# Value projection packed into 128-row slabs over all batches, with probability chunks placed at matching partitions and a zeroed fourth row group

A Trainium2 kernel in Tile, reviewed for correctness before it was run.

## The reference

~~~python
import numpy as np
import jax
import jax.numpy as jnp
def _softmax(x, axis=-1):
    return jax.nn.softmax(x, axis=axis)
def _gelu(x):
    return jax.nn.gelu(x, approximate=True)
def _silu(x):
    return jax.nn.silu(x)
def _sigmoid(x):
    return jax.nn.sigmoid(x)
def _layernorm(x, axis=-1, eps=1e-05):
    m = jnp.mean(x, axis=axis, keepdims=True)
    v = jnp.var(x, axis=axis, keepdims=True)
    return (x - m) / jnp.sqrt(v + eps)
def _scatter_add(tgt, idx, src, axis=0):
    return tgt.at[idx].add(src)
def _segment_sum(src, seg, n):
    return jax.ops.segment_sum(src, seg, n)
kernel_name = 'mk_xattn_seq_d1_seqx_r2_da25b8'
def setup_inputs(seed: int=0):
    np.random.seed(seed)
    _w = jnp.asarray
    def _rec_inputs():
        import jax
        import jax.numpy as jnp
        _rk = jax.random.key(seed)
        x = -0.0002928 + 1 * jax.random.normal(jax.random.fold_in(_rk, 1), (4, 2048, 512), jnp.float32)
        _lenS = 2048 - jax.random.randint(jax.random.fold_in(_rk, 7), (4,), 0, max(1, 2048 // 4) + 1, jnp.int32)
        _lenS2 = 77 - jax.random.randint(jax.random.fold_in(_rk, 8), (4,), 0, max(1, 77 // 4) + 1, jnp.int32)
        _ctx_1024P = jax.random.normal(jax.random.fold_in(_rk, 11), (4, 16, 512), jnp.float32)
        _ctx_1024c = jax.random.dirichlet(jax.random.fold_in(_rk, 511), 0.3 * jnp.ones((16,), jnp.float32), (4, 77))
        _ctx_1024t = jnp.einsum('bsk,bkd->bsd', _ctx_1024c, _ctx_1024P)
        _ctx_1024t = _ctx_1024t * jax.lax.rsqrt(jnp.mean(jnp.square(_ctx_1024t)) + 1e-12) * 0.953939
        ctx_1024 = -1.39393e-06 + 0.999914 * (_ctx_1024t + 0.3 * jax.random.normal(jax.random.fold_in(_rk, 611), (4, 77, 512), jnp.float32))
        _validS = jnp.arange(2048)[None, :] < _lenS[:, None]
        _validS2 = jnp.arange(77)[None, :] < _lenS2[:, None]
        _causal = jnp.tril(jnp.ones((2048, 2048), dtype=bool))
        mask_BxSxS2_bk1 = jnp.broadcast_to(_validS2[:, None, :], (4, 2048, 77))
        return (x, ctx_1024, mask_BxSxS2_bk1)
    x, ctx_1024, mask_BxSxS2_bk1 = _rec_inputs()
    def _L0_xattn_setup():
        import jax, jax.numpy as jnp
        import numpy as np
        B, S, D, H = (2, 1024, 512, 16)
        HD = D // H
        EPS = 1e-05
        key = jax.random.key(seed)
        ks = jax.random.split(key, 9)
        q = jax.random.normal(ks[0], (B, S, D), dtype=jnp.float32)
        k = jax.random.normal(ks[1], (B, S, D), dtype=jnp.float32)
        v = jax.random.normal(ks[2], (B, S, D), dtype=jnp.float32)
        sc = 1.0 / np.sqrt(D)
        wq = jax.random.normal(ks[3], (D, D), dtype=jnp.float32) * sc
        wk = jax.random.normal(ks[4], (D, D), dtype=jnp.float32) * sc
        wv = jax.random.normal(ks[5], (D, D), dtype=jnp.float32) * sc
        wo = jax.random.normal(ks[6], (D, D), dtype=jnp.float32) * sc
        gamma = jnp.ones((D,), dtype=jnp.float32)
        beta = jnp.zeros((D,), dtype=jnp.float32)
        causal = ~jnp.tril(jnp.ones((S, S), dtype=bool))
        mask = jnp.broadcast_to(causal, (B, S, S))
        return {'q': q, 'k': k, 'v': v, 'wq': wq, 'wk': wk, 'wv': wv, 'wo': wo, 'gamma': gamma, 'beta': beta, 'mask': mask}
    _L0_xattn_all = _L0_xattn_setup()
    _L0_xattn_in = {k: v for k, v in _L0_xattn_all.items() if k in ('wq', 'wk', 'wv', 'wo', 'gamma', 'beta')}
    del _L0_xattn_all
    return {'x': x, 'ctx_1024': ctx_1024, 'mask_BxSxS2_bk1': mask_BxSxS2_bk1, 'L0_xattn_wq': _L0_xattn_in['wq'], 'L0_xattn_wk': _L0_xattn_in['wk'], 'L0_xattn_wv': _L0_xattn_in['wv'], 'L0_xattn_wo': _L0_xattn_in['wo'], 'L0_xattn_gamma': _L0_xattn_in['gamma'], 'L0_xattn_beta': _L0_xattn_in['beta']}
def reference(x, ctx_1024, mask_BxSxS2_bk1, L0_xattn_wq, L0_xattn_wk, L0_xattn_wv, L0_xattn_wo, L0_xattn_gamma, L0_xattn_beta):
    import jax
    import jax.numpy as jnp
    def _L0_xattn_ref(q, k, v, wq, wk, wv, wo, gamma, beta, mask):
        import jax, jax.numpy as jnp
        import numpy as np
        B, S, D, H = (2, 1024, 512, 16)
        HD = D // H
        EPS = 1e-05
        Bq, Lq, _ = q.shape
        Lk = k.shape[1]
        qs = (q @ wq).reshape(Bq, Lq, H, HD).transpose(0, 2, 1, 3)
        ks_ = (k @ wk).reshape(Bq, Lk, H, HD).transpose(0, 2, 1, 3)
        vs = (v @ wv).reshape(Bq, Lk, H, HD).transpose(0, 2, 1, 3)
        scores = jnp.einsum('bhqd,bhkd->bhqk', qs, ks_) / jnp.sqrt(jnp.float32(HD))
        scores = jnp.where(mask[:, None, :, :], -jnp.inf, scores)
        attn_w = jax.nn.softmax(scores, axis=-1)
        attn = jnp.einsum('bhqk,bhkd->bhqd', attn_w, vs)
        attn = attn.transpose(0, 2, 1, 3).reshape(Bq, Lq, H * HD)
        out = attn @ wo + q
        mu = jnp.mean(out, axis=-1, keepdims=True)
        var = jnp.mean((out - mu) ** 2, axis=-1, keepdims=True)
        return (out - mu) / jnp.sqrt(var + EPS) * gamma + beta
    x = _L0_xattn_ref(x, ctx_1024, ctx_1024, L0_xattn_wq, L0_xattn_wk, L0_xattn_wv, L0_xattn_wo, L0_xattn_gamma, L0_xattn_beta, mask_BxSxS2_bk1)
    return x
_drawn_inputs = setup_inputs
def setup_inputs(seed=0):
    import zlib
    import numpy as np
    out = dict(_drawn_inputs(seed))
    spreads = {'L0_xattn_gamma': (1.0, 0.2), 'L0_xattn_beta': (0.0, 0.1)}
    factors = {}
    for name, (base, spread) in spreads.items():
        noise = np.random.default_rng([zlib.crc32(name.encode()), seed]).standard_normal(out[name].shape)
        drawn = base * np.exp(spread * noise) if base else spread * noise
        out[name] = jnp.asarray(drawn.astype(out[name].dtype))
    for name, factor in factors.items():
        out[name] = (out[name] * factor).astype(out[name].dtype)
    return out
~~~

## The kernel before

This version passed the check below.

~~~python
import contextlib
from contextlib import ExitStack
import concourse.bass as bass
import concourse.tile as tile
from concourse import mybir
from concourse._compat import with_exitstack
F32 = mybir.dt.float32
F32R = mybir.dt.float32r
BF16 = mybir.dt.bfloat16
U8 = mybir.dt.uint8
AF = mybir.ActivationFunctionType
ALU = mybir.AluOpType
AX = mybir.AxisListType
PSUM = bass.MemoryType.PSUM
P = 128
D = 512
H = 16
HD = 32
NK = 77
TAIL_K = 19
NK2 = NK + TAIL_K
NP = H // 2
PW = 160
GH = 4
NG = H // GH
HEADS = [GH * g + j for j in range(GH) for g in range(NG)]
NC_D = D // P
BLK = 256
GRP = 2 * BLK
MASKED = -3.0e38
EPS = 1.0e-5
WARM = 10
NPB = 3
KSCALE = 1.0 / HD**0.5
LATE = 48
CUT = 27
ORDER = """
S54 i31 O49 x50 T54.0 T54.3 e54.0 T54.2 T54.1 e54.3 q58 S55 +49 k47 j31 x51 Q59 t53 e54.1 T55.1 P26.4s e54.2 T55.2
P26.6s P26.9g s49 V25 P26.1s k46 T55.0 x52 u49 e55.2 P26.8s q59 T55.3 P26.5s P26.7g S56 a25.0 r54 P26.10s y49 e55.1
Q63 P26.11s T56.1 n54 T56.0 P26.3s a25.1 e55.0 b25.0 b25.1 f47 t54 e55.3 S57 O51 q63 e56.0 r55 T56.3 n55 w47 T56.2
e56.3 x53 T57.0 T57.1 S58 e57.0 f46 T57.3 O48 t55 e56.2 T57.2 P27.4s e57.1 P27.5g z49 P26.0s P27.10g +51 Q61 w46
e56.1 P26.2g T58.3 P27.6s P27.3g +48 P27.7g P27.8a r56 s48 n56 e57.3 Q62 T58.0 x54 P27.0s s51 e58.0 P27.2s u48 T58.2
w49 T58.1 e58.3 Q60 q61 y48 e57.2 x55 t56 P27.9s e58.2 P27.11s S59 q60 P27.1s r57 q62 V26 n57 e58.1 T59.3 T59.1 r58
X50 T59.0 a26.0 n58 T59.2 e59.0 t57 S60 e59.1 O50 b26.0 P28.3g P28.8s z48 P28.9g a26.1 P28.6s e59.2 T60.1 P28.0g w48
T60.3 P28.2g P28.4s T60.0 e59.3 P28.10s V27 b26.1 P28.11s s50 O52 r59 a27.1 y50 e60.1 T60.2 n59 t58 a27.0 e60.2 S61
b27.1 u50 t59 e60.3 X53 u51 T61.1 P29.10s O53 e60.0 P29.11g b27.0 P28.5s P29.2g T61.0 x56 P28.7a P29.9g +52 P28.1s
e61.1 T61.3 P29.6s x57 S62 s53 P29.7s e61.0 P29.5s O55 T61.2 P29.0s r60 y53 e61.2 P29.3s x58 x59 T62.2 n60 T62.0
P29.1s e61.3 T62.3 S63 T62.1 u53 P29.8a t60 V28 e62.3 P29.4g x60 x61 z50 X54 r61 w50 +55 e62.2 n61 T63.1 X56 T63.0
a28.1 O54 e62.0 s52 t61 u52 e63.1 b28.1 x62 x63 P30.8g P30.7s V29 a28.0 y52 P30.2g P30.10a P30.4s b28.0 P30.0g P30.6s
P30.5a y51 P30.3g O56 z53 P30.11g P30.1s e62.1 T63.2 P30.9g z52 a29.0 r62 a29.1 z51 X57 e63.0 T63.3 n62 w51 w52 s54
O57 e63.2 b29.1 h63.0 b29.0 m63.0 e63.3 t62 u54 V30 h63.1 U62.8s s56 m63.1 U62.9s s57 O59 a30.0 U62.0s u56 U62.4a t63
w53 a30.1 U62.5g U62.2s y54 U63.0a U63.11g U62.10s y56 U62.1g O58 U62.11s U63.1a s55 u57 U63.4s U62.6a U62.7s b30.1
U63.10g z54 U62.3s U63.8a U63.9g b30.0 X60 U63.6g U63.5a U63.7s y55 O61 w54 +59 u55 U63.2s +58 U63.3s z55 y57 w55 O60
s58 s59 u58 +61 u59 s61 W62 y58 W63 c62 s60 u61 X62 c63 d62 u60 d63 O62 y61 y60 z57 y59 X63 z56 z58 O63 z59 z60 s62
w60 z61 s63 u62 w61 w58 w59 y62 w57 u63 w56 y63 z62 z63 w62 w63
"""
@with_exitstack
def xattn_layernorm(
    ctx: ExitStack,
    tc: tile.TileContext,
    x: bass.AP,
    xT: bass.AP,
    xT0: bass.AP,
    ctxT: bass.AP,
    mask: bass.AP,
    wq: bass.AP,
    wk: bass.AP,
    wv: bass.AP,
    wo: bass.AP,
    gamma: bass.AP,
    beta: bass.AP,
    out: bass.AP,
):
    nc = tc.nc
    NB = mask.shape[0]
    TPB = mask.shape[2]
    NT = NB * TPB
    NBLK = NT // 2
    ctx.enter_context(tc.manual_schedule())
    const = ctx.enter_context(tc.tile_pool(name="const", bufs=1))
    sb = ctx.enter_context(tc.tile_pool(name="sb", bufs=2))
    ps = ctx.enter_context(tc.tile_pool(name="ps", bufs=8, space=PSUM))
    def bank(name):
        return ps.tile([P, 512], F32, tag="mm", name=name)
    const.tile([P, 96], F32, name="pad")
    wqh = const.tile([P, NC_D, D], F32R, name="wqh")
    wql = const.tile([P, NC_D, D], F32R, name="wql")
    woh = const.tile([P, NC_D, D], F32R, name="woh")
    wol = const.tile([P, NC_D, D], F32R, name="wol")
    kct = const.tile([P, NG, NB, NK2], F32, name="kct")
    vsb = const.tile([NK2, NB, D], F32, name="vsb")
    gam = const.tile([P, D], F32, name="gam")
    bet = const.tile([P, D], F32, name="bet")
    small = const.tile([P, 128], F32, name="small")
    ident = const.tile([P, D // 2], F32, name="ident")
    warm = ident.bitcast(BF16)
    ident = ident[:, :P]
    mhalf, mneg, gates = small[:, 0:2], small[:, 2:4], small[:, 4:5]
    pbuf = [const.tile([P, NP, PW], F32, name=f"pbuf{i}") for i in range(NPB)]
    vm = small[:NK2, 64:128].rearrange("p (a r) -> p a r", a=2)
    stage_a = sb.tile([P, 2, NC_D, D], F32, tag="PT", name="stage_a")
    stage_b = sb.tile([P, 2, NC_D, D], F32, tag="PT", name="stage_b")
    ctx_f = sb.tile([P, NC_D, NB, NK2], F32, tag="B", name="ctx_f")
    ctx_h = sb.tile([P, NC_D, NB, NK2], F32R, tag="B", name="ctx_h")
    wvh = [sb.tile([P, D], F32R, tag="o", bufs=8, name=f"wvh{c}") for c in range(NC_D)]
    wv2 = [sb.tile([P, 2, D], F32R, tag=t, name=f"wvl{t}") for t in ("AH", "AL")]
    wvl = [wv2[c // 2][:, c % 2] for c in range(NC_D)]
    ctx_2 = [sb.tile([P, 2, NB, NK2], F32R, tag=t, name=f"ctx_l{t}") for t in ("AH", "AL")]
    ctx_s = [[ctx_h[:, c], ctx_2[c // 2][:, c % 2]] for c in range(NC_D)]
    def wview(w, c):
        return w[c * P : (c + 1) * P, :]
    def split(hi, lo, src):
        nc.scalar.copy(hi, src)
        nc.vector.tensor_tensor(lo, src, hi.bitcast(F32), ALU.subtract)
    def keys_of(h):
        return slice(TAIL_K, NK2) if h % 2 == 0 else slice(0, NK)
    fx, gx, qd, qp, bat, pts = {}, {}, {}, {}, {}, {}
    scs, nmax, sums, bts, at, pas = {}, {}, {}, {}, {}, {}
    od, pos, mvs, rns, vd, ris, ends = {}, {}, {}, {}, {}, {}, []
    def load_xT(g, c):
        fx[g, c] = sb.tile([P, 2, GRP], F32, tag="xtf", name=f"xtf_{g}_{c}")
        nc.sync.dma_start(fx[g, c], xT[g, :, c : c + 2])
    def cast_xT(g, c):
        if g not in gx:
            gx[g] = [sb.tile([P, NC_D, GRP], F32R, tag=t, name=f"{t}_{g}") for t in ("xth", "xtl")]
        nc.scalar.copy(gx[g][0][:, c : c + 2], fx[g, c])
    def split_xT(g, c):
        h, l = (a[:, c : c + 2] for a in gx[g])
        nc.gpsimd.tensor_tensor(l, fx.pop((g, c)), h.bitcast(F32), ALU.subtract)
    def q_rows(pq, m, g, rs):
        h, l = gx[g]
        n = 0
        for c in range(NC_D):
            for w, r in ((wqh, h), (wqh, l), (wql, h)):
                nc.tensor.matmul(pq, w[:, c, m * P : (m + 1) * P], r[:, c, rs], start=(n == 0), stop=(n == 11))
                n += 1
    def q_visit(g, m):
        if g not in qd:
            qd[g] = sb.tile([P, NG, GRP], F32, tag="q", name=f"q_{g}")
        pq = qp[g, m] = bank(f"pq_{g}_{m}")
        if g:
            q_rows(pq, m, g, slice(0, GRP))
        else:
            for i in range(2):
                q_rows(pq[:, i * BLK : (i + 1) * BLK], m + i, 0, slice(BLK, GRP))
    def q_evac(g, m):
        pq = qp.pop((g, m))
        if g:
            nc.vector.tensor_copy(qd[g][:, m, :], pq)
        else:
            nc.vector.tensor_copy(qd[0][:, m : m + 2, BLK:], pq.rearrange("p (m r) -> p m r", m=2))
    def keys_part(pks, m, cs):
        for c in cs:
            n = 0
            for w, i in ((woh, 0), (woh, 1), (wol, 0)):
                nc.tensor.matmul(
                    pks[m][:, : NB * (NK + 1)],
                    w[:, c, m * P : (m + 1) * P],
                    ctx_s[c][i][:, :, : NK + 1],
                    start=(c == 0 and n == 0),
                    stop=(c == NC_D - 1 and n == 2),
                )
                n += 1
    def keys_evac(pks, m):
        for i, eng in ((m, nc.scalar), (m + 1, nc.vector)):
            pk = pks[i][:, : NB * (NK + 1)].rearrange("p (b k) -> p b k", b=NB)[:, :, :NK]
            for dst, src in ((kct[:, i, :, TAIL_K:], pk), (kct[:, i, :, :TAIL_K], pk[:, :, NK - TAIL_K :])):
                if eng is nc.scalar:
                    eng.activation(dst, src, AF.Copy, scale=KSCALE)
                else:
                    eng.tensor_scalar(dst, src, KSCALE, None, ALU.mult)
    def value_rows():
        vi = sb.tile([NK2, 2, 32], F32, tag="o", bufs=8, name="vi")
        for q0 in range(0, NK2, 32):
            for a, (z0, z1) in enumerate(((NK, NK2), (NK - TAIL_K, NK))):
                nc.vector.memset(vi[q0 : q0 + 32, a], 1.0)
                lo, hi = max(z0, q0), min(z1, q0 + 32)
                if lo < hi:
                    nc.vector.memset(vi[q0 : q0 + 32, a, lo - q0 : hi - q0], 0.0)
        nc.vector.transpose(vm, vi)
    def values(b):
        pv = bank(f"pv_{b}")
        n = 0
        for c in range(NC_D):
            for i, v in ((0, wvh), (0, wvl), (1, wvh)):
                nc.tensor.matmul(pv[:NK2, :], ctx_s[c][i][:, b, :], v[c], start=(n == 0), stop=(n == 11))
                n += 1
        vd[b] = pv
    def values_evac(b):
        pv = vd.pop(b)[:NK2].rearrange("p (q a d) -> p q a d", a=2, d=HD)
        for a in range(2):
            nc.vector.tensor_scalar(
                vsb[:, b].rearrange("p (q a d) -> p q a d", a=2, d=HD)[:, :, a], pv[:, :, a], vm[:, a, 0:1], None, ALU.mult
            )
    def load_wv():
        for c in range(NC_D):
            nc.sync.dma_start(stage_b[:, 0, c], wview(wv, c))
            nc.gpsimd.dma_start(wvh[c], wview(wv, c))
    def gate(src):
        nc.gpsimd.tensor_copy(gates, src)
    def split_wv():
        for c in range(NC_D):
            nc.vector.tensor_tensor(wvl[c], stage_b[:, 0, c], wvh[c].bitcast(F32), ALU.subtract)
    def load_wo():
        for c in range(NC_D):
            nc.sync.dma_start(stage_b[:, 1, c], wview(wo, c))
        nc.gpsimd.dma_start(woh, wo.rearrange("(c p) e -> p c e", p=P))
        nc.sync.dma_start(gam, gamma.to_broadcast((P, D)))
        nc.sync.dma_start(bet, beta.to_broadcast((P, D)))
    def split_wo(c):
        nc.vector.tensor_tensor(wol[:, c], stage_b[:, 1, c], woh[:, c].bitcast(F32), ALU.subtract)
    def load_mask(b):
        m8 = sb.tile([P, TPB, NK], U8, tag="m8", bufs=1, name=f"m8_{b}")
        nc.sync.dma_start(m8, mask[b])
        mb = sb.tile([P, TPB, NK2], BF16, tag="mb", name=f"mb_{b}")
        nz = sb.tile([P, TPB], F32, tag="nz", name=f"nz_{b}")
        bat[b] = (mb, nz, m8)
    def mask_bias(b, ts=slice(0, TPB)):
        mb, nz, m8 = bat[b]
        nc.vector.tensor_scalar(mb[:, ts, TAIL_K:], m8[:, ts], MASKED, None, ALU.mult)
        nc.vector.tensor_scalar(mb[:, ts, :TAIL_K], m8[:, ts, NK - TAIL_K :], MASKED, None, ALU.mult)
    def mask_nan(b):
        mb, nz, m8 = bat[b]
        nc.vector.tensor_reduce(nz, m8, AX.X, ALU.min)
        nc.vector.tensor_scalar(nz, nz, 3.0e38, 10.0, ALU.mult, ALU.mult)
        nc.vector.tensor_scalar(nz, nz, 0.0, EPS, ALU.mult, ALU.add)
    def scores(t):
        qs = qd[t // 4]
        nmax[t] = sb.tile([P, H], F32, tag="nm", bufs=3, name=f"nm_{t}")
        sums[t] = sb.tile([P, H], F32, tag="sum", bufs=3, name=f"sum_{t}")
        sc = scs[t] = [bank(f"sc_{t}_{j}") for j in range(GH)]
        for g in range(NG):
            for half in range(0, P, P // 2):
                for j in range(GH):
                    q = slice(HD * j, HD * (j + 1))
                    r0 = (t % 4) * P + half
                    nc.tensor.matmul(
                        sc[j][half : half + P // 2, g * NK : (g + 1) * NK],
                        qs[q, g, r0 : r0 + P // 2],
                        kct[q, g, t // TPB, keys_of(j)],
                        start=True,
                        stop=True,
                    )
    def maxima(t, lo, hi):
        pb = pbuf[t % NPB]
        mb = bat[t // TPB][0]
        nm = nmax[t]
        for h in HEADS[lo:hi]:
            g, j = divmod(h, GH)
            nc.vector.tensor_tensor_reduce(
                pb[:, h // 2, (h % 2) * NK : (h % 2 + 1) * NK],
                scs[t][j][:, g * NK : (g + 1) * NK],
                mb[:, t % TPB, keys_of(h)],
                -1.0,
                3.0e38,
                ALU.add,
                ALU.min,
                accum_out=nm[:, h : h + 1],
            )
    def exps(t, lo, hi):
        pb = pbuf[t % NPB]
        for h in HEADS[lo:hi]:
            nc.scalar.activation(
                pb[:, h // 2, (h % 2) * NK : (h % 2 + 1) * NK],
                pb[:, h // 2, (h % 2) * NK : (h % 2 + 1) * NK],
                AF.Exp,
                bias=nmax[t][:, h : h + 1],
                scale=-1.0,
                accum_out=sums[t][:, h : h + 1],
            )
    def recip(t):
        ris[t] = sb.tile([P, H], F32, tag="ri", bufs=3, name=f"ri_{t}")
        nc.vector.reciprocal(ris[t], sums[t])
    def normalise(t):
        pv = pbuf[t % NPB][:, :, : 2 * NK].rearrange("p q (a k) -> p q a k", a=2)
        rv = ris[t].rearrange("p (q a) -> p q a", a=2)[:, :, :, None]
        nc.gpsimd.tensor_tensor(pv, pv, rv.to_broadcast((P, NP, 2, NK)), ALU.mult)
    def half_view(ap, r):
        return ap.rearrange("p (g r a) -> p g r a", r=2, a=2)[:, :, r]
    def recip_half(t, r):
        if t not in ris:
            ris[t] = sb.tile([P, H], F32, tag="ri", bufs=3, name=f"ri_{t}")
        nc.vector.reciprocal(half_view(ris[t], r), half_view(sums[t], r))
    def normalise_half(t, r):
        pv = pbuf[t % NPB].rearrange("p (g r) w -> p g r w", r=2)[:, :, r, : 2 * NK]
        pv = pv.rearrange("p g (a k) -> p g a k", a=2)
        rv = half_view(ris[t], r)[:, :, :, None]
        nc.gpsimd.tensor_tensor(pv, pv, rv.to_broadcast((P, NG, 2, NK)), ALU.mult)
    def transp(t):
        b, tt = divmod(t, 2)
        if b not in bts:
            bts[b] = sb.tile([P, 5, 2 * NP * 32], F32, tag="B", name=f"B_{b}")
        if b < NBLK - 1:
            bt = bts[b].rearrange("p c (q t r) -> p c q t r", q=NP, t=2)[:, :, :, tt, :]
        else:
            bt = bts[b].rearrange("p c (t q r) -> p c q t r", q=NP, t=2)[:, :, :, tt, :]
        nc.vector.transpose(
            bt.rearrange("p c q r -> p q c r"),
            pbuf[t % NPB].rearrange("p q (c r) -> p q c r", c=5),
        )
    def regroup_part(b, n, queue, cols=slice(0, 2 * NP * 32)):
        if b not in pts:
            pts[b] = sb.tile([P, 4, 2, 2 * NP * 32], F32, tag="PT", name=f"PT_{b}")
        c, i = divmod(n, 4)
        bt = bts[b][32 * i : 32 * i + 32, :, cols]
        src = bt[:, 2:3].to_broadcast((32, 2, cols.stop - cols.start)) if c == 2 else bt[:, c : c + 4 : 3]
        queue.dma_start(pts[b][32 * c : 32 * c + 32, i, :, cols], src)
    def regroup(b):
        for n in range(12):
            regroup_part(b, n, nc.sync)
    def regroup_tile(t, n, queue):
        tt = t % 2
        regroup_part(t // 2, n, queue, slice(tt * NP * 32, (tt + 1) * NP * 32))
    def av(b):
        pt = pts[b].rearrange("p i a (q t r) -> p i a q t r", q=NP, t=2)
        for i in range(2):
            pas[b, i] = bank(f"pa_{b}_{i}")
        for g in range(NG):
            for j in range(GH):
                h = g * GH + j
                nc.tensor.matmul(
                    pas[b, g // 2][HD * j : HD * (j + 1), (g % 2) * BLK : (g % 2 + 1) * BLK],
                    vsb[:, 2 * b // TPB, HD * h : HD * (h + 1)],
                    pt[:NK2, :, h % 2, h // 2].rearrange("p i t r -> p t i r"),
                    start=True,
                    stop=True,
                )
    def av_tile(t):
        b, tt = divmod(t, 2)
        pt = pts[b].rearrange("p i a (t q r) -> p i a t q r", q=NP, t=2)
        pas[b, tt] = bank(f"pa_{b}_{tt}")
        for g in range(NG):
            for j in range(GH):
                h = g * GH + j
                nc.tensor.matmul(
                    pas[b, tt][HD * j : HD * (j + 1), g * P : (g + 1) * P],
                    vsb[:, t // TPB, HD * h : HD * (h + 1)],
                    pt[:NK2, :, h % 2, tt, h // 2],
                    start=True,
                    stop=True,
                )
    def at_part(b, k, i, by_tile):
        if by_tile:
            return at[b][k][:, :, i * P : (i + 1) * P], pas[b, i].rearrange("p (m r) -> p m r", m=NG)
        return at[b][k][:, 2 * i : 2 * i + 2], pas[b, i].rearrange("p (m r) -> p m r", m=2)
    def av_hi(b, i, by_tile=False):
        if b not in at:
            at[b] = [sb.tile([P, NG, BLK], F32R, tag=t, name=f"{t}_{b}") for t in ("AH", "AL")]
        nc.scalar.copy(*at_part(b, 0, i, by_tile))
    def av_lo(b, i, by_tile=False):
        hv, pv = at_part(b, 0, i, by_tile)
        nc.vector.tensor_tensor(at_part(b, 1, i, by_tile)[0], pv, hv.bitcast(F32), ALU.subtract)
    def load_x(t):
        if t < NT - 8:
            od[t] = sb.tile([P, D], F32, tag="o", bufs=8, name=f"o_{t}")
        elif t < NT - 4:
            if not ends:
                ends.append(sb.tile([P, NC_D, GRP], F32R, tag="xth", name="o_end").bitcast(F32))
            od[t] = ends[0][:, t % 4]
        else:
            if t % 2 == 0:
                ends.append(sb.tile([P, 2, GRP], F32, tag="xtf", name=f"o_end_{t}"))
            od[t] = ends[-1][:, t % 2]
        nc.sync.dma_start(od[t], x[t * P : (t + 1) * P, :])
    def resid(t):
        pos[t] = bank(f"po_{t}")
        nc.tensor.matmul(pos[t], ident, od[t], start=True, stop=False)
    def o_proj(t):
        b, tt = divmod(t, 2)
        rs = slice(tt * P, tt * P + P)
        ah, al = at[b]
        first = t not in pos
        if first:
            pos[t] = bank(f"po_{t}")
        for c in range(NC_D):
            for n, (a, w) in enumerate(((ah, woh), (ah, wol), (al, woh))):
                nc.tensor.matmul(
                    pos[t],
                    a[:, c, rs],
                    w[:, c, :],
                    start=(first and c == 0 and n == 0),
                    stop=(c == NC_D - 1 and n == 2),
                )
    def residual(t):
        nc.vector.tensor_tensor(od[t], pos.pop(t), od[t], ALU.add)
    def moments(t):
        b, tt = divmod(t, 2)
        st = sb.tile([P, 6], F32, tag="st", bufs=3, name=f"st_{t}")
        nc.vector.bn_stats(st, od[t])
        if tt == 0:
            mvs[b] = sb.tile([P, 2, 2], F32, tag="mv", bufs=3, name=f"mv_{b}")
            rns[b] = sb.tile([P, 2, 2], F32, tag="rn", bufs=3, name=f"rn_{b}")
        mv, rn = mvs[b], rns[b]
        nc.vector.bn_aggr(mv[:, tt, :], st)
        nz = bat[t // TPB][1]
        if tt == 1:
            k = (t - 1) % TPB
            nc.gpsimd.tensor_tensor(rn[:, 0, :], mv[:, :, 1], nz[:, k : k + 2], ALU.add)
            nc.gpsimd.tensor_tensor(rn[:, 0, :], rn[:, 0, :], mhalf, ALU.pow)
            nc.gpsimd.tensor_tensor(rn[:, 1, :], mv[:, :, 0], rn[:, 0, :], ALU.mult)
            nc.gpsimd.tensor_tensor(rn[:, 1, :], rn[:, 1, :], mneg, ALU.mult)
    def scale(t):
        o = od[t]
        tt = t % 2
        rn = rns[t // 2]
        nc.scalar.activation(o, o, AF.Identity, bias=rn[:, 1, tt : tt + 1], scale=rn[:, 0, tt : tt + 1])
    def affine(t):
        o = od[t]
        nc.gpsimd.tensor_tensor(o, o, gam, ALU.mult)
        nc.gpsimd.tensor_tensor(o, o, bet, ALU.add)
    def store(t):
        nc.sync.dma_start(out[t * P : (t + 1) * P, :], od.pop(t))
    def moments_one(t):
        st = sb.tile([P, 6], F32, tag="st", bufs=3, name=f"st_{t}")
        nc.vector.bn_stats(st, pos.get(t, od[t]))
        mvs[t, 1] = sb.tile([P, 4], F32, tag="mvt", bufs=64 - LATE, name=f"mvt_{t}")
        nc.vector.bn_aggr(mvs[t, 1][:, :2], st)
    def rsqrt_one(t):
        mv = mvs[t, 1]
        k = t % TPB
        nc.gpsimd.tensor_tensor(mv[:, 2:3], mv[:, 1:2], bat[t // TPB][1][:, k : k + 1], ALU.add)
        nc.gpsimd.tensor_tensor(mv[:, 2:3], mv[:, 2:3], mhalf[:, :1], ALU.pow)
    def centre(t):
        nc.vector.scalar_tensor_tensor(od[t], pos.pop(t, od[t]), mvs[t, 1][:, 0:1], gam, ALU.subtract, ALU.mult)
    def finish(t):
        nc.vector.scalar_tensor_tensor(od[t], od[t], mvs[t, 1][:, 2:3], bet, ALU.mult, ALU.add)
    nc.vector.memset(warm, 0.0)
    nc.gpsimd.memset(mhalf, -0.5)
    nc.gpsimd.memset(mneg, -1.0)
    for pb in pbuf:
        nc.gpsimd.memset(pb[:, :, 2 * NK :], 0.0)
    pw = bank("pw")
    for i in range(WARM):
        nc.tensor.matmul(pw, warm[:, :P], warm, start=True, stop=True)
    for c in range(0, NC_D, 2):
        fx[0, c] = sb.tile([P, 2, GRP], F32, tag="xtf", name=f"xtf_0_{c}")
    gx[0] = [sb.tile([P, NC_D, GRP], F32R, tag=t, name=f"{t}_0") for t in ("xth", "xtl")]
    qd[0] = sb.tile([P, NG, GRP], F32, tag="q", name="q_0")
    x0h, x0l = (a[:, :, :BLK] for a in gx[0])
    f0 = {c: fx[0, c].rearrange("p c r -> p (c r)").rearrange("p (h c r) -> p h c r", h=2, c=2) for c in (0, 2)}
    for c in range(0, NC_D, 2):
        nc.sync.dma_start(f0[c][:, 0], xT0[0, :, c : c + 2])
        nc.sync.dma_start(stage_a[:, 0, c], wview(wq, c))
        nc.sync.dma_start(stage_a[:, 0, c + 1], wview(wq, c + 1))
    for c in range(0, NC_D, 2):
        nc.sync.dma_start(ctx_f[:, c : c + 2], ctxT[:, c : c + 2])
    for c in range(NC_D):
        nc.sync.dma_start(stage_a[:, 1, c], wview(wk, c))
    load_mask(0)
    for c in range(0, NC_D, 2):
        nc.sync.dma_start(f0[c][:, 1], xT0[1, :, c : c + 2])
    value_rows()
    pq0 = [bank(f"pq_0_{m}") for m in range(NG)]
    for c in range(NC_D):
        split(x0h[:, c], x0l[:, c], f0[c // 2 * 2][:, 0, c % 2])
        split(wqh[:, c], wql[:, c], stage_a[:, 0, c])
        for m in range(NG):
            for n, (w, r) in enumerate(((wqh, x0h), (wqh, x0l), (wql, x0h))):
                nc.tensor.matmul(
                    pq0[m][:, :BLK],
                    w[:, c, m * P : (m + 1) * P],
                    r[:, c, :],
                    start=(c == 0 and n == 0),
                    stop=(c == NC_D - 1 and n == 2),
                )
    for c in range(NC_D):
        split(ctx_s[c][0], ctx_s[c][1], ctx_f[:, c])
        split(woh[:, c], wol[:, c], stage_a[:, 1, c])
    for m in range(0, NG, 2):
        nc.scalar.copy(qd[0][:, m, :BLK], pq0[m][:, :BLK])
        nc.vector.tensor_copy(qd[0][:, m + 1, :BLK], pq0[m + 1][:, :BLK])
    pks = [bank(f"pk_{m}") for m in range(NG)]
    for c in range(NC_D):
        for m in range(NG):
            keys_part(pks, m, (c,))
    for c in range(0, NC_D, 2):
        split(*(a[:, c : c + 2, BLK:] for a in gx[0]), f0[c][:, 1])
    q_visit(0, 0)
    mask_bias(0, slice(0, 1))
    gate(stage_a[:, 1, NC_D - 1, D - 1 :])
    load_wv()
    for m in range(0, NG, 2):
        keys_evac(pks, m)
    for c in range(0, NC_D, 2):
        fx[1, c] = stage_a[:, 0, c : c + 2]
        nc.sync.dma_start(fx[1, c], xT[1, :, c : c + 2])
    for c in range(0, NC_D, 2):
        load_xT(2, c)
    NGRP = NT // 4
    early = {0: [(0, 2)], 1: [(1, 0), (1, 1)], 2: [(1, 2), (1, 3)]}
    casts = {0: [(1, 0), (1, 2)], 2: [(2, 0), (2, 2)]}
    def visits(u):
        return early.get(u) or [divmod(u + 5, 4)] * (u + 5 < 4 * NGRP)
    def pieces(u):
        return casts.get(u) or [((u + 8) // 4, u % 4)] * (u + 8 < 4 * NGRP)
    evac = [(0, 0)]
    for u in range(0, 2 * CUT, 2):
        n = u // 2
        m, k = divmod(u, TPB)
        for q in pieces(u + 2):
            if u >= 4:
                load_xT(*q)
        for t in (u - 4, u - 3):
            if t >= 0:
                load_x(t)
        scores(u)
        maxima(u, 0, H // 2)
        for q in evac:
            q_evac(*q)
        maxima(u, H // 2, H)
        for q in pieces(u):
            cast_xT(*q)
        exps(u, 0, H)
        for v in list(vd):
            values_evac(v)
        for q in pieces(u):
            split_xT(*q)
        if u == 0:
            mask_bias(0, slice(1, TPB))
            split_wv()
        if u >= 6:
            o_proj(u - 6)
        for v in {2: (0,), 4: (2, 3)}.get(u, ()):
            values(v)
        for q in visits(u):
            q_visit(*q)
        if u >= 6:
            residual(u - 6)
            moments(u - 6)
        if u == 4:
            transp(2)
        if u == 2:
            load_xT(*pieces(4)[0])
        if u:
            transp(u - 1)
            regroup(n - 1)
        if u >= 8:
            scale(u - 8)
            scale(u - 7)
        if u >= 8:
            affine(u - 8)
        for q in visits(u):
            q_evac(*q)
        if u == 0:
            load_wo()
            nc.gpsimd.memset(ident, 0.0)
            nc.gpsimd.affine_select(ident, ident, [[-1, P]], ALU.not_equal, 1.0, base=0, channel_multiplier=1)
        if u == 2:
            split_wo(0)
            split_wo(1)
        if k == TPB - 6 and m + 1 < NB:
            load_mask(m + 1)
        if k == TPB - 4 and m + 1 < NB:
            mask_bias(m + 1)
        if k == TPB - 2 and m + 1 < NB:
            mask_nan(m + 1)
        recip(u)
        if u >= 4:
            av(n - 2)
            av_hi(n - 2, 0)
            av_hi(n - 2, 1)
        scores(u + 1)
        maxima(u + 1, 0, H // 4)
        if u >= 4:
            av_lo(n - 2, 0)
        maxima(u + 1, H // 4, H // 2)
        if u >= 4:
            av_lo(n - 2, 1)
        maxima(u + 1, H // 2, H)
        normalise(u)
        if u >= 8:
            affine(u - 7)
        for v in list(vd):
            values_evac(v)
        exps(u + 1, 0, H // 4)
        exps(u + 1, H // 4, H)
        if u >= 5:
            o_proj(u - 5)
        if u >= 5:
            residual(u - 5)
        if u != 2:
            transp(u)
        for v in {2: (1,)}.get(u, ()):
            values(v)
        evac = visits(u + 1)
        for q in evac:
            q_visit(*q)
        if u >= 5:
            moments(u - 5)
        if u == 0:
            mask_nan(0)
        if u == 2:
            split_wo(2)
            split_wo(3)
        recip(u + 1)
        normalise(u + 1)
        if u >= 8:
            store(u - 8)
            store(u - 7)
    tile_ops = {
        "S": scores, "r": recip, "n": normalise, "t": transp, "W": av_tile, "x": load_x, "X": resid, "O": o_proj,
        "+": residual, "u": rsqrt_one, "y": centre, "z": finish, "k": scale, "f": affine, "w": store,
    }
    tile_parts = {"T": maxima, "e": exps}
    visits = {"Q": q_visit, "q": q_evac}
    inputs = {"g": load_xT, "i": cast_xT, "j": split_xT}
    q4, by = H // 4, {"s": nc.sync, "a": nc.scalar, "g": nc.gpsimd}
    def do(op, k, part=0, queue="s"):
        if op in tile_ops:
            tile_ops[op](k)
        elif op in tile_parts:
            tile_parts[op](k, q4 * part, q4 * part + q4)
        elif op == "s":
            (moments_one if k >= LATE else moments)(k)
        elif op in "hm":
            (recip_half if op == "h" else normalise_half)(k, part)
        elif op in visits:
            visits[op](*divmod(k, 4))
        elif op in inputs:
            inputs[op](k // 2, k % 2 * 2)
        elif op == "P":
            regroup_part(k, part, by[queue])
        elif op == "U":
            regroup_tile(k, part, by[queue])
        elif op == "V":
            av(k)
        elif op in "ab":
            (av_hi if op == "a" else av_lo)(k, part)
        else:
            (av_hi if op == "c" else av_lo)(k // 2, k % 2, True)
    for word in ORDER.split():
        op, (k, part) = word[0], (word[1:] + ".").split(".")[:2]
        queue = part[-1:] if part[-1:].isalpha() else ""
        do(op, int(k), int(part[: len(part) - len(queue)] or 0), queue or "s")
def kernel(
    x,
    ctx_1024,
    mask_BxSxS2_bk1,
    L0_xattn_wq,
    L0_xattn_wk,
    L0_xattn_wv,
    L0_xattn_wo,
    L0_xattn_gamma,
    L0_xattn_beta,
):
    import numpy as np
    import concourse.bacc as bacc
    from concourse.bass_utils import run_bass_kernel_spmd
    x = np.asarray(x)
    c = np.asarray(ctx_1024)
    mk = np.asarray(mask_BxSxS2_bk1)
    B, S, Dm = x.shape
    NKc = c.shape[1]
    N = B * S
    xf = np.ascontiguousarray(x.reshape(N, Dm))
    arrays = {
        "x": xf,
        "xT": np.ascontiguousarray(xf.reshape(N // GRP, GRP, Dm // P, P).transpose(0, 3, 2, 1)),
        "xT0": np.ascontiguousarray(xf[:GRP].reshape(2, BLK, Dm // P, P).transpose(0, 3, 2, 1)),
        "ctxT": np.ascontiguousarray(
            np.concatenate([c, c[:, NK - TAIL_K :]], 1).reshape(B, NK2, Dm // P, P).transpose(3, 2, 0, 1)
        ),
        "mask": np.ascontiguousarray(mk.reshape(B, S // P, P, NKc).transpose(0, 2, 1, 3)),
        "wq": np.ascontiguousarray(L0_xattn_wq),
        "wk": np.ascontiguousarray(L0_xattn_wk),
        "wv": np.ascontiguousarray(L0_xattn_wv),
        "wo": np.ascontiguousarray(L0_xattn_wo),
        "gamma": np.ascontiguousarray(L0_xattn_gamma).reshape(1, Dm),
        "beta": np.ascontiguousarray(L0_xattn_beta).reshape(1, Dm),
    }
    nc = bacc.Bacc("TRN2", target_bir_lowering=False, num_devices=1, dynamic_dma_scratch_size=8192)
    args = [
        nc.dram_tensor(n, a.shape, mybir.dt.from_np(a.dtype), kind="ExternalInput").ap() for n, a in arrays.items()
    ]
    o = nc.dram_tensor("out", (N, Dm), F32, kind="ExternalOutput").ap()
    with tile.TileContext(nc, schedule_with_timeline_sim=True) as tc:
        xattn_layernorm(tc, *args, o)
    r = run_bass_kernel_spmd(nc, [arrays], core_ids=[0])
    return r.results[0]["out"].reshape(B, S, Dm)
~~~

## The change

The four batches hold 4 x 96 context rows, which is exactly three full 128-row slabs, so the value projection needs three accumulation groups instead of four. Each batch's three 32-key chunks then sit at the partitions given by `place(b, c)`, and the regroup DMAs put the transposed probabilities at the same places. The attention-value matmul contracts over all 128 partitions. The fourth row group is neutralised by zero rows in the values and a blank block in the probability buffers, written for the first two blocks of a batch, one for each of the two `PT` slots.

~~~diff
--- before.py
+++ after.py
@@ -87,18 +87,17 @@
     wql = const.tile([P, NC_D, D], F32R, name="wql")
     woh = const.tile([P, NC_D, D], F32R, name="woh")
     wol = const.tile([P, NC_D, D], F32R, name="wol")
     kct = const.tile([P, NG, NB, NK2], F32, name="kct")
-    vsb = const.tile([NK2, NB, D], F32, name="vsb")
+    vsb = const.tile([P, NB, D], F32, name="vsb")
     gam = const.tile([P, D], F32, name="gam")
     bet = const.tile([P, D], F32, name="bet")
     small = const.tile([P, 128], F32, name="small")
     ident = const.tile([P, D // 2], F32, name="ident")
-    warm = ident.bitcast(BF16)
+    warm, zero = ident.bitcast(BF16), ident[:, P:]
     ident = ident[:, :P]
     mhalf, mneg, gates = small[:, 0:2], small[:, 2:4], small[:, 4:5]
     pbuf = [const.tile([P, NP, PW], F32, name=f"pbuf{i}") for i in range(NPB)]
-    vm = small[:NK2, 64:128].rearrange("p (a r) -> p a r", a=2)
     stage_a = sb.tile([P, 2, NC_D, D], F32, tag="PT", name="stage_a")
     stage_b = sb.tile([P, 2, NC_D, D], F32, tag="PT", name="stage_b")
     ctx_f = sb.tile([P, NC_D, NB, NK2], F32, tag="B", name="ctx_f")
     ctx_h = sb.tile([P, NC_D, NB, NK2], F32R, tag="B", name="ctx_h")
@@ -168,31 +167,36 @@
                 if eng is nc.scalar:
                     eng.activation(dst, src, AF.Copy, scale=KSCALE)
                 else:
                     eng.tensor_scalar(dst, src, KSCALE, None, ALU.mult)
+    def place(b, c):
+        return 32 * ((3 * b + c) % 4)
     def value_rows():
-        vi = sb.tile([NK2, 2, 32], F32, tag="o", bufs=8, name="vi")
-        for q0 in range(0, NK2, 32):
-            for a, (z0, z1) in enumerate(((NK, NK2), (NK - TAIL_K, NK))):
-                nc.vector.memset(vi[q0 : q0 + 32, a], 1.0)
-                lo, hi = max(z0, q0), min(z1, q0 + 32)
-                if lo < hi:
-                    nc.vector.memset(vi[q0 : q0 + 32, a, lo - q0 : hi - q0], 0.0)
-        nc.vector.transpose(vm, vi)
-    def values(b):
-        pv = bank(f"pv_{b}")
+        vi = sb.tile([P, NB, 2, 32], F32, tag="o", bufs=8, name="vi")
+        vt = sb.tile([P, NB, 2, 32], F32, tag="o", bufs=8, name="vt")
+        nc.gpsimd.memset(vi, 1.0)
+        for b in range(NB):
+            nc.gpsimd.memset(vi[place(b, 1) : place(b, 1) + 32, b, 1, NK - TAIL_K - 32 :], 0.0)
+            nc.gpsimd.memset(vi[place(b, 2) : place(b, 2) + 32, b, 0, NK - 64 :], 0.0)
+            nc.gpsimd.memset(vi[place(b, 2) : place(b, 2) + 32, b, 1, : NK - 64], 0.0)
+            nc.gpsimd.memset(vi[place(b, 3) : place(b, 3) + 32, b], 0.0)
+        nc.vector.transpose(vt.rearrange("p b a r -> p (b a r)"), vi.rearrange("p b a r -> p (b a r)"))
+        vd["rows"] = vt
+    def values(i):
+        pv = bank(f"pv_{i}")
         n = 0
         for c in range(NC_D):
-            for i, v in ((0, wvh), (0, wvl), (1, wvh)):
-                nc.tensor.matmul(pv[:NK2, :], ctx_s[c][i][:, b, :], v[c], start=(n == 0), stop=(n == 11))
+            for k, v in ((0, wvh), (0, wvl), (1, wvh)):
+                keys = ctx_s[c][k].rearrange("p b k -> p (b k)")[:, i * P : (i + 1) * P]
+                nc.tensor.matmul(pv, keys, v[c], start=(n == 0), stop=(n == 11))
                 n += 1
-        vd[b] = pv
-    def values_evac(b):
-        pv = vd.pop(b)[:NK2].rearrange("p (q a d) -> p q a d", a=2, d=HD)
-        for a in range(2):
-            nc.vector.tensor_scalar(
-                vsb[:, b].rearrange("p (q a d) -> p q a d", a=2, d=HD)[:, :, a], pv[:, :, a], vm[:, a, 0:1], None, ALU.mult
-            )
+        vd[i] = pv
+    def values_evac(i):
+        pv = vd.pop(i).rearrange("p (q a d) -> p q a d", a=2, d=HD)
+        for b, p0, p1 in {0: ((0, 0, P), (1, 96, P)), 1: ((1, 0, 96), (2, 64, P)), 2: ((2, 0, 64), (3, 0, P))}[i]:
+            vb = vsb[p0:p1, b].rearrange("p (q a d) -> p q a d", a=2, d=HD)
+            for a in range(2):
+                nc.vector.tensor_scalar(vb[:, :, a], pv[p0:p1, :, a], vd["rows"][p0:p1, b, a, 0:1], None, ALU.mult)
     def load_wv():
         for c in range(NC_D):
             nc.sync.dma_start(stage_b[:, 0, c], wview(wv, c))
             nc.gpsimd.dma_start(wvh[c], wview(wv, c))
@@ -300,12 +304,17 @@
         )
     def regroup_part(b, n, queue, cols=slice(0, 2 * NP * 32)):
         if b not in pts:
             pts[b] = sb.tile([P, 4, 2, 2 * NP * 32], F32, tag="PT", name=f"PT_{b}")
+            if 2 * b % TPB in (0, 2):
+                r0 = place(2 * b // TPB, 3)
+                blank = pts[b][r0 : r0 + 32].rearrange("p i a (n w) -> p (i a n) w", w=P)
+                nc.sync.dma_start(blank, zero[r0 : r0 + 32, None, :].to_broadcast(blank.shape))
         c, i = divmod(n, 4)
         bt = bts[b][32 * i : 32 * i + 32, :, cols]
         src = bt[:, 2:3].to_broadcast((32, 2, cols.stop - cols.start)) if c == 2 else bt[:, c : c + 4 : 3]
-        queue.dma_start(pts[b][32 * c : 32 * c + 32, i, :, cols], src)
+        r0 = place(2 * b // TPB, c)
+        queue.dma_start(pts[b][r0 : r0 + 32, i, :, cols], src)
     def regroup(b):
         for n in range(12):
             regroup_part(b, n, nc.sync)
     def regroup_tile(t, n, queue):
@@ -320,9 +329,9 @@
                 h = g * GH + j
                 nc.tensor.matmul(
                     pas[b, g // 2][HD * j : HD * (j + 1), (g % 2) * BLK : (g % 2 + 1) * BLK],
                     vsb[:, 2 * b // TPB, HD * h : HD * (h + 1)],
-                    pt[:NK2, :, h % 2, h // 2].rearrange("p i t r -> p t i r"),
+                    pt[:, :, h % 2, h // 2].rearrange("p i t r -> p t i r"),
                     start=True,
                     stop=True,
                 )
     def av_tile(t):
@@ -334,9 +343,9 @@
                 h = g * GH + j
                 nc.tensor.matmul(
                     pas[b, tt][HD * j : HD * (j + 1), g * P : (g + 1) * P],
                     vsb[:, t // TPB, HD * h : HD * (h + 1)],
-                    pt[:NK2, :, h % 2, tt, h // 2],
+                    pt[:, :, h % 2, tt, h // 2],
                     start=True,
                     stop=True,
                 )
     def at_part(b, k, i, by_tile):
@@ -510,18 +519,18 @@
         maxima(u, H // 2, H)
         for q in pieces(u):
             cast_xT(*q)
         exps(u, 0, H)
-        for v in list(vd):
+        for v in [v for v in vd if v != "rows"]:
             values_evac(v)
         for q in pieces(u):
             split_xT(*q)
         if u == 0:
             mask_bias(0, slice(1, TPB))
             split_wv()
         if u >= 6:
             o_proj(u - 6)
-        for v in {2: (0,), 4: (2, 3)}.get(u, ()):
+        for v in {2: (0,), 4: (2,)}.get(u, ()):
             values(v)
         for q in visits(u):
             q_visit(*q)
         if u >= 6:
@@ -569,9 +578,9 @@
         maxima(u + 1, H // 2, H)
         normalise(u)
         if u >= 8:
             affine(u - 7)
-        for v in list(vd):
+        for v in [v for v in vd if v != "rows"]:
             values_evac(v)
         exps(u + 1, 0, H // 4)
         exps(u + 1, H // 4, H)
         if u >= 5:
~~~

## The check

The check is the build for the chip, then a run in the instruction-level simulator with its race detector on. The run must end, and the outputs must be finite and agree with the reference within bounds. The ways it can end:

A. it passes
B. a data race: two accesses to the same memory (SBUF, PSUM or DRAM) that nothing orders, a PSUM bank conflict among them
C. a semaphore race: a wait that different increments can meet, or an increment or clear that is not ordered with a wait and can change what the wait sees
D. deadlock or hang: instructions wait on each other for ever, whether the build finds the cycle, the simulator stops, or the run times out
E. NaN or inf turns up in an output or on the way
F. wrong values: finite, but they differ from the reference by more than the check allows
G. a read of memory that was never written or still holds another tile's data, or an access out of bounds
H. the build refuses the kernel: no space, an operand or instruction that the hardware rules do not allow, or a check of the builder such as low-precision accumulation
I. the chip stops the program with an error

## The review, before the run

**Slab arithmetic: safe.** Batch b's row k is flattened column 96b+k.
- Slab 0 holds b0 rows 0–95 at partitions 0–95 and b1 rows 0–31 at 96–127.
- Slab 1 holds b1 rows 32–95 at 0–63 and b2 rows 0–63 at 64–127.
- Slab 2 holds b2 rows 64–95 at 0–31 and b3 rows 0–95 at 32–127.
- `place` gives chunk starts 0/32/64 for b0, 96/0/32 for b1, 64/96/0 for b2 and 32/64/96 for b3. These agree, and the free groups start at 96, 64, 32 and 0.

**Values evacuation: safe.** The ranges in `values_evac` cover all 128 partitions of each `vsb[:, b]` exactly once. Output, PSUM input and pointer scalar share a start partition, always a multiple of 32. Blank rows become finite data times 0.

**Mask rows: safe.**
- Chunk 1 zeroes columns 26–31 for odd heads (rows 58–63).
- Chunk 2 zeroes 13–31 for even heads and 0–12 for odd heads.
- Chunk 3 is all zero.
- The blockwise 32x32 transpose turns these into per-partition scalars equal to the old `vm`.

**Slots and banks: safe.**
- Tag `o` holds `vi`, `vt` and four `wvh`, six of eight. `o_0` and `o_1` fill it at u=4.
- `o_2` and `o_3` come at u=6. By then `vi`, `vt` and `wvh` have had their last readers, `values(2)` and its evacuation at u=4.
- `values` takes one PSUM bank fewer, so bank pressure falls.
- The `"rows"` key is filtered out of both evacuation loops. Slabs 0, 1 and 2 are each evacuated once, before any batch needs them.

**Blank DMA: safe as an operation.** `zero` is the upper half of `ident`, cleared by `memset(warm, 0.0)` and not touched by the later identity build. Destination and broadcast source are both [32, 32, 128]. As the tile's first write, it waits for the slot's previous tile to be released.

**Probability buffer: the place deserving least trust.** `pts[b]` is a fresh tile per block: `sb.tile([P, 4, 2, 2 * NP * 32], F32, tag="PT", ...)`, with two slots. The twelve regroup DMAs write three 32-row groups, 96 rows. The fourth is written only under `if 2 * b % TPB in (0, 2)`. With TPB = 16 that means b = 0, 1, 8, 9, 16, 17, 24, 25.

The consumer now reads every partition in every block: `pt[:, :, h % 2, h // 2]` in `av`, and the same in `av_tile`. The old code read only `pt[:NK2, ...]`, which the DMAs covered fully.

- Block 0: PT_0 is blanked at rows 96–127, and `av(0)` is fully covered.
- Block 1: PT_1 takes the other slot and is blanked too.
- Block 2: `2 * 2 % 16 = 4`, so there is no blank. PT_2 reuses PT_0's slot, and the DMAs write rows 0–95 only.
- `av(2)`, issued at u=8, streams rows 96–127 of PT_2. Those bytes were last written through PT_0.

On bare memory they would still be zero, and the order is sound: PE waited for the blank before `av(0)`, and `av(2)` follows on the same engine. So this is neither a race nor wrong arithmetic.

Ownership is the problem. The zeros belong to the released tile PT_0, and no instruction writes them as PT_2. The simulator refuses most reads of bytes that still belong to an earlier tile. The padding in `pbuf` survives reuse only because those are `const` tiles; `PT` is a rotating tag. The same gap affects 24 of the 32 blocks.

**Cure.** Blank the fourth group in every block, hold two permanent `PT` buffers as const tiles, or limit the contraction to written rows.

**Numerics.** Three-term splits and accumulation flags are unchanged, and the extra contraction rows are 0 x 0.

Chances: A 9%, B 2%, C 1%, D 2%, E 2%, F 2%, G 79%, H 3%, I 0%.

Forecast: G

## The result

The version read memory that it had not written, or went out of bounds.

~~~text
RuntimeError: Attempt to read data for sbuf tensor PT_2_1181 (id: 88) accessed memory that's potentially conflicting with
  - PT_0_694 (line 307, id: 58)
~~~

## The repair

A later version passed the same check. Against the failing version:

~~~diff
--- before.py
+++ after.py
@@ -99,6 +99,7 @@
     pbuf = [const.tile([P, NP, PW], F32, name=f"pbuf{i}") for i in range(NPB)]
     stage_a = sb.tile([P, 2, NC_D, D], F32, tag="PT", name="stage_a")
     stage_b = sb.tile([P, 2, NC_D, D], F32, tag="PT", name="stage_b")
+    stages = (stage_a, stage_b)
     ctx_f = sb.tile([P, NC_D, NB, NK2], F32, tag="B", name="ctx_f")
     ctx_h = sb.tile([P, NC_D, NB, NK2], F32R, tag="B", name="ctx_h")
     wvh = [sb.tile([P, D], F32R, tag="o", bufs=8, name=f"wvh{c}") for c in range(NC_D)]
@@ -304,7 +305,7 @@
         )
     def regroup_part(b, n, queue, cols=slice(0, 2 * NP * 32)):
         if b not in pts:
-            pts[b] = sb.tile([P, 4, 2, 2 * NP * 32], F32, tag="PT", name=f"PT_{b}")
+            pts[b] = stages[b % 2].rearrange("p i a n -> p (i a n)").rearrange("p (i a n) -> p i a n", i=4, a=2)
             if 2 * b % TPB in (0, 2):
                 r0 = place(2 * b // TPB, 3)
                 blank = pts[b][r0 : r0 + 32].rearrange("p i a (n w) -> p (i a n) w", w=P)
~~~

## Which parts matter

Each of these was run through the same check:

- only the part of the repair at lines 102 to 102 (from `ctx_f = sb.tile([P, NC_D, NB, NK2], F32, tag="B", name="ctx_f")`) of the failing version: read memory that it had not written, or went out of bounds, as before

## Why

The fault is a mismatch between the rows that each probability tile gets written and the rows that its reader takes.

`regroup_part` allocates a fresh tile per block with `pts[b] = sb.tile([P, 4, 2, 2 * NP * 32], F32, tag="PT", name=f"PT_{b}")`. The tag rotates over two slots, because pool `sb` has `bufs=2`. Twelve DMAs (24 for the last block, which is regrouped tile by tile) then fill three 32-row groups, `r0 = place(2 * b // TPB, c)` for c = 0, 1, 2. The fourth group is written only under `if 2 * b % TPB in (0, 2)`.

TPB is 2048 / 128 = 16, so that test holds for blocks 0, 1, 8, 9, 16, 17, 24 and 25. The other 24 of 32 blocks write 96 rows. The change also widened the reader: `av` and `av_tile` now stream `pt[:, ...]`, where the passing version streamed `pt[:NK2, ...]`, exactly the 96 written rows.

Blocks 0 and 1 are blanked and read cleanly. Block 2 gives 2 * 2 % 16 = 4, so no blank is issued. For batch 0 the free group is `place(0, 3)` = 96, so rows 96–127 of PT_2 have no writer. `regroup(n - 1)` fills the other rows of PT_2 at u = 6. `av(n - 2)` reads all 128 rows at u = 8.

In the slot that PT_2 took, rows 96–127 were last written through PT_0. The simulator refuses such a read, and its message names that pair: `PT_2_1181` conflicting with `PT_0_694 (line 307, id: 58)`. Line 307 is the `sb.tile` call. The message gives neither the reading instruction nor the partitions; those follow from the code, where only `av` and `av_tile` read `pts`.

The repair works through the line that replaces the allocation: `pts[b] = stages[b % 2]`, rearranged. `stage_a` and `stage_b` hold 2 * 4 * 512 = 4096 floats per partition, the same as 4 * 2 * 512, so the view fits. No later tile takes the `PT` tag. All even blocks are one tile and all odd blocks another, so zeros written for blocks 0 and 1 still belong to the tile that blocks 2 to 7 read. At each batch change the free group moves, for example to `place(1, 3)` = 64, and blocks 8 and 9 blank it in both buffers.

The line `stages = (stage_a, stage_b)` only supplies the name. Run alone, it failed as before. The allocation line cannot work without that name, and it was not run by itself.

This is a cure and not only a silenced check. The zeros meant to outlive a block are now held in a tile that outlives it. Which buffer a block uses is fixed by `b % 2` rather than by which slot happens to be free. Accesses to both buffers remain under dependency tracking.

The evidence does not settle which bytes the failing version would have read, since the simulator stopped first. Blanking the fourth group in every block would also give each tile a writer for all 128 rows (not run).

## On a chip

Probably no harm: on bare memory rows 96–127 would still hold the zeros written through PT_0, and `values_evac` has multiplied the matching `vsb` rows by 0, so even finite leftovers would add nothing. This rests on the code alone; no run on a chip is shown.

## The review in hindsight

The review was right in letter, place and mechanism. The deciding step was listing the blocks that pass `2 * b % TPB in (0, 2)` and setting that against the widened read. It then took block 2: "PT_2 reuses PT_0's slot, and the DMAs write rows 0–95 only." The tool named exactly that pair. It also separated the value of the bytes from their ownership, which kept it from forecasting a pass because the zeros would still be there.

One entry in the list of cures needs a qualification: "limit the contraction to written rows." That does not work as a single matmul in every batch. Batch 1 places its chunks at 96, 0 and 32, and batch 2 at 64, 96 and 0, so the written rows are not one contiguous range. The Trainium skill's page "SBUF — State Buffer" says an operand's partitions come from dimension 0 alone, stepping exactly one row. The contraction would have to be split there. The other cures were sound in kind: two permanent buffers is in effect what the repair does.

## What to carry to other kernels

When a change widens a read, list for every trip which rows of that tile are written, and compare them, row by row, with the rows read. Padding written once and relied on later should live in a tile that lasts as long as the reliance; a rotating tag gives a new tile at each `sb.tile` call, and the simulator refuses most reads of an earlier tile's bytes even where the old bytes would be right. Look hard at a fill under a condition such as "first use of each slot", because it counts slots while ownership goes by tile.
